# Reordering the closing down-projection matmuls of the last batch across the four row tiles, and the wait values derived from that order

A Trainium2 kernel in raw Bass, reviewed for correctness before it was run.

## The reference

~~~python
import numpy as np
import jax
import jax.numpy as jnp
def _softmax(x, axis=-1):
    return jax.nn.softmax(x, axis=axis)
def _gelu(x):
    return jax.nn.gelu(x, approximate=True)
def _silu(x):
    return jax.nn.silu(x)
def _sigmoid(x):
    return jax.nn.sigmoid(x)
def _layernorm(x, axis=-1, eps=1e-05):
    m = jnp.mean(x, axis=axis, keepdims=True)
    v = jnp.var(x, axis=axis, keepdims=True)
    return (x - m) / jnp.sqrt(v + eps)
def _scatter_add(tgt, idx, src, axis=0):
    return tgt.at[idx].add(src)
def _segment_sum(src, seg, n):
    return jax.ops.segment_sum(src, seg, n)
kernel_name = 'mk_flamingo_gated_d1_seqx_r4_6e7309'
def setup_inputs(seed: int=0):
    np.random.seed(seed)
    _w = jnp.asarray
    def _rec_inputs():
        import jax
        import jax.numpy as jnp
        _rk = jax.random.key(seed)
        x = -0.0005207 + 1.001 * jax.random.normal(jax.random.fold_in(_rk, 1), (4, 512, 512), jnp.float32)
        _lenS = 512 - jax.random.randint(jax.random.fold_in(_rk, 7), (4,), 0, max(1, 512 // 4) + 1, jnp.int32)
        _lenS2 = 512 - jax.random.randint(jax.random.fold_in(_rk, 8), (4,), 0, max(1, 512 // 4) + 1, jnp.int32)
        _ctx_2048P = jax.random.normal(jax.random.fold_in(_rk, 12), (4, 16, 512), jnp.float32)
        _ctx_2048c = jax.random.dirichlet(jax.random.fold_in(_rk, 512), 0.3 * jnp.ones((16,), jnp.float32), (4, 512))
        _ctx_2048t = jnp.einsum('bsk,bkd->bsd', _ctx_2048c, _ctx_2048P)
        _ctx_2048t = _ctx_2048t * jax.lax.rsqrt(jnp.mean(jnp.square(_ctx_2048t)) + 1e-12) * 0.953939
        ctx_2048 = -5.72187e-05 + 0.999849 * (_ctx_2048t + 0.3 * jax.random.normal(jax.random.fold_in(_rk, 612), (4, 512, 512), jnp.float32))
        _validS = jnp.arange(512)[None, :] < _lenS[:, None]
        _validS2 = jnp.arange(512)[None, :] < _lenS2[:, None]
        _causal = jnp.tril(jnp.ones((512, 512), dtype=bool))
        mask_BxSx4224_bf0 = jnp.logical_not(jnp.ones((4, 512, 1056), dtype=bool))
        _g = jax.random.normal(jax.random.fold_in(_rk, 9001), (2, 1), jnp.float32)
        _g = jnp.sign(_g) * jnp.maximum(jnp.abs(_g), 1.0) + (_g == 0) * 1.0
        g_xattn = _g[0]
        g_ffn = _g[1]
        return (x, ctx_2048, mask_BxSx4224_bf0, g_xattn, g_ffn)
    x, ctx_2048, mask_BxSx4224_bf0, g_xattn, g_ffn = _rec_inputs()
    def _L0_xattn_setup():
        import jax, jax.numpy as jnp
        import numpy as np
        import math
        DIM = 512
        B, Q_LEN, KV_LEN = (8, 128, 1024)
        key = jax.random.key(seed)
        ks = jax.random.split(key, 8)
        x = jax.random.normal(ks[0], (B, Q_LEN, DIM), dtype=jnp.float32)
        mask = jnp.zeros((B, Q_LEN, KV_LEN + Q_LEN), dtype=bool)
        k_cache = jax.random.normal(ks[1], (B, KV_LEN, DIM), dtype=jnp.float32)
        v_cache = jax.random.normal(ks[2], (B, KV_LEN, DIM), dtype=jnp.float32)
        scale = 1.0 / math.sqrt(DIM)
        wq = jax.random.normal(ks[3], (DIM, DIM), dtype=jnp.float32) * scale
        wk = jax.random.normal(ks[4], (DIM, DIM), dtype=jnp.float32) * scale
        wv = jax.random.normal(ks[5], (DIM, DIM), dtype=jnp.float32) * scale
        wo = jax.random.normal(ks[6], (DIM, DIM), dtype=jnp.float32) * scale
        return {'x': x, 'mask': mask, 'k_cache': k_cache, 'v_cache': v_cache, 'wq': wq, 'wk': wk, 'wv': wv, 'wo': wo}
    _L0_xattn_all = _L0_xattn_setup()
    _L0_xattn_in = {k: v for k, v in _L0_xattn_all.items() if k in ('wq', 'wk', 'wv', 'wo')}
    del _L0_xattn_all
    def _L0_ffn_setup():
        import jax, jax.numpy as jnp
        import numpy as np
        @jax.custom_vjp
        def ste_sign(x):
            return jnp.sign(x)
        def _ste_fwd(x):
            return (jnp.sign(x), None)
        def _ste_bwd(_, g):
            return (g,)
        ste_sign.defvjp(_ste_fwd, _ste_bwd)
        D_MODEL = 512
        D_HIDDEN = 2048
        key = jax.random.key(seed)
        k_x, k_up, k_dn = jax.random.split(key, 3)
        x = jax.random.normal(k_x, (2, 512, D_MODEL), dtype=jnp.float32)
        up_weight = jax.random.normal(k_up, (D_HIDDEN, D_MODEL), dtype=jnp.float32) * 0.02
        down_weight = jax.random.normal(k_dn, (D_MODEL, D_HIDDEN), dtype=jnp.float32) * 0.02
        up_scale = jnp.ones((D_HIDDEN,), dtype=jnp.float32)
        down_scale = jnp.ones((D_MODEL,), dtype=jnp.float32)
        output_scale = jnp.ones((1,), dtype=jnp.float32)
        return {'x': x, 'up_weight': up_weight, 'down_weight': down_weight, 'up_scale': up_scale, 'down_scale': down_scale, 'output_scale': output_scale}
    _L0_ffn_all = _L0_ffn_setup()
    _L0_ffn_in = {k: v for k, v in _L0_ffn_all.items() if k in ('up_weight', 'down_weight', 'up_scale', 'down_scale', 'output_scale')}
    del _L0_ffn_all
    return {'x': x, 'ctx_2048': ctx_2048, 'mask_BxSx4224_bf0': mask_BxSx4224_bf0, 'g_xattn': g_xattn, 'g_ffn': g_ffn, 'L0_xattn_wq': _L0_xattn_in['wq'], 'L0_xattn_wk': _L0_xattn_in['wk'], 'L0_xattn_wv': _L0_xattn_in['wv'], 'L0_xattn_wo': _L0_xattn_in['wo'], 'L0_ffn_up_weight': _L0_ffn_in['up_weight'], 'L0_ffn_down_weight': _L0_ffn_in['down_weight'], 'L0_ffn_up_scale': _L0_ffn_in['up_scale'], 'L0_ffn_down_scale': _L0_ffn_in['down_scale'], 'L0_ffn_output_scale': _L0_ffn_in['output_scale']}
def reference(x, ctx_2048, mask_BxSx4224_bf0, g_xattn, g_ffn, L0_xattn_wq, L0_xattn_wk, L0_xattn_wv, L0_xattn_wo, L0_ffn_up_weight, L0_ffn_down_weight, L0_ffn_up_scale, L0_ffn_down_scale, L0_ffn_output_scale):
    import jax
    import jax.numpy as jnp
    def _L0_xattn_ref(x, mask, k_cache, v_cache, wq, wk, wv, wo):
        import jax, jax.numpy as jnp
        import numpy as np
        import math
        DIM = 512
        B, Q_LEN, KV_LEN = (8, 128, 1024)
        q = jnp.einsum('bsd,ed->bse', x, wq)
        k_new = jnp.einsum('bsd,ed->bse', x, wk)
        v_new = jnp.einsum('bsd,ed->bse', x, wv)
        k = jnp.concatenate([k_cache, k_new], axis=1)
        v = jnp.concatenate([v_cache, v_new], axis=1)
        scale = 1.0 / math.sqrt(q.shape[-1])
        scores = jnp.einsum('bqd,bkd->bqk', q, k) * scale
        attn = jax.nn.softmax(scores, axis=-1)
        out = jnp.einsum('bqk,bkd->bqd', attn, v)
        return jnp.einsum('bqd,ed->bqe', out, wo)
    def _L0_ffn_ref(x, up_weight, down_weight, up_scale, down_scale, output_scale):
        import jax, jax.numpy as jnp
        import numpy as np
        @jax.custom_vjp
        def ste_sign(x):
            return jnp.sign(x)
        def _ste_fwd(x):
            return (jnp.sign(x), None)
        def _ste_bwd(_, g):
            return (g,)
        ste_sign.defvjp(_ste_fwd, _ste_bwd)
        D_MODEL = 512
        D_HIDDEN = 2048
        up_w = ste_sign(up_weight)
        down_w = ste_sign(down_weight)
        hidden = jnp.einsum('bsd,hd->bsh', x, up_w) * up_scale
        hidden = jax.nn.relu(hidden)
        out = jnp.einsum('bsh,dh->bsd', hidden, down_w) * down_scale
        return out * output_scale
    x = x + jnp.tanh(g_xattn[0]) * _L0_xattn_ref(_layernorm(x, axis=-1), mask_BxSx4224_bf0, ctx_2048, ctx_2048, L0_xattn_wq, L0_xattn_wk, L0_xattn_wv, L0_xattn_wo)
    x = x + jnp.tanh(g_ffn[0]) * _L0_ffn_ref(_layernorm(x, axis=-1), L0_ffn_up_weight, L0_ffn_down_weight, L0_ffn_up_scale, L0_ffn_down_scale, L0_ffn_output_scale)
    return x
_drawn_inputs = setup_inputs
def setup_inputs(seed=0):
    import zlib
    import numpy as np
    out = dict(_drawn_inputs(seed))
    spreads = {'L0_ffn_up_scale': (1.0, 0.2), 'L0_ffn_down_scale': (1.0, 0.2)}
    factors = {}
    for name, (base, spread) in spreads.items():
        noise = np.random.default_rng([zlib.crc32(name.encode()), seed]).standard_normal(out[name].shape)
        drawn = base * np.exp(spread * noise) if base else spread * noise
        out[name] = jnp.asarray(drawn.astype(out[name].dtype))
    for name, factor in factors.items():
        out[name] = (out[name] * factor).astype(out[name].dtype)
    return out
~~~

## The kernel before

This version passed the check below.

~~~python
from contextlib import ExitStack
import concourse.bass as bass
from concourse import mybir
F32 = mybir.dt.float32
F32R = mybir.dt.float32r
ALU = mybir.AluOpType
ACT = mybir.ActivationFunctionType
AX = mybir.AxisListType
P = 128
HI, LO = 0, 1
PASSES = ((HI, HI), (HI, LO), (LO, HI))
def gated_block(nc, x, ctx_kv, ctx_turned, g_xattn, g_ffn, wk, wq, wv, wo, ffn_w, up_scale, down_scale,
                output_scale, out):
    BATCH, ROWS, DIM = x.shape
    HC = ffn_w.shape[0]
    RT = ROWS // P
    DC = DIM // P
    KEYS = ctx_kv.shape[1] + ROWS
    KC = KEYS // P
    EPS = 1e-5
    SCALE = float(DIM) ** -0.5
    assert RT == 4 and DC == 4 and KC == 8 and HC == 16 and BATCH == 4
    W_K, W_Q, W_V, W_O = range(4)
    TURNS_BATCH = 2 * RT + RT
    TURNS_ALL = RT + TURNS_BATCH * BATCH
    PROJS_FIRST = 2 * DC
    PROJS_BATCH = 4 * 4
    PROJS_ALL = PROJS_FIRST + PROJS_BATCH * (BATCH - 1) + 2 * 4
    SPLIT = {W_K: 0, W_Q: DC, W_O: 2 * DC, W_V: 3 * DC}
    def turn0(b):
        return RT + TURNS_BATCH * b
    def proj0(b):
        return PROJS_FIRST + PROJS_BATCH * b
    row_tiles = "(r p) d -> p r d"
    x_v = x.rearrange("b (r p) d -> b p r d", p=P)
    ctx_v = ctx_kv.rearrange("b (r p) d -> b p r d", p=P)
    ctx_turned_v = ctx_turned.rearrange("b (c p) k -> b p c k", p=P)
    out_v = out.rearrange("b (r p) d -> p (b r) d", p=P)
    with ExitStack() as stack:
        def sb(name, shape, dt=F32):
            return stack.enter_context(nc.sbuf_tensor(name, shape, dt))
        def pb(name, shape):
            return stack.enter_context(nc.psum_tensor(name, shape, F32))
        def sem(name):
            return stack.enter_context(nc.semaphore(name))
        rows = sb("rows", [P, BATCH * RT, DIM])
        weights = sb("weights", [P, 4, 2, DC, DIM], F32R)
        four_x = sb("four_x", [P, 4, 2, DC, ROWS], F32R)
        xT, qT = four_x[:, 0], four_x[:, 1]
        ctx_side = four_x[:, 2]
        new_side = four_x[:, 3]
        probsT = sb("probsT", [P, 2, KC, ROWS], F32R)
        probs = sb("probs", [P, 2, KEYS])
        raw_ctx = sb("raw_ctx", [P, RT, DIM])
        raw_w = sb("raw_w", [P, 2, DIM])
        normed = sb("normed", [P, RT, DIM])
        out_gain = sb("out_gain", [P, DIM])
        ident = sb("ident", [P, P])
        hid_gain = sb("hid_gain", [P, HC])
        stats = sb("stats", [P, RT, 6])
        mean_var = sb("mean_var", [P, RT, 2])
        var_eps = sb("var_eps", [P, RT])
        minus_half = sb("minus_half", [P, RT])
        eps = sb("eps", [P, RT])
        rstd = sb("rstd", [P, RT])
        neg_max = sb("neg_max", [P, RT])
        row_sum = sb("row_sum", [P, RT])
        row_inv = sb("row_inv", [P, RT])
        row_gain = sb("row_gain", [P, RT])
        gates_raw = sb("gates_raw", [P, 3])
        gates = sb("gates", [P, 2])
        ffn_gain = sb("ffn_gain", [P, 1])
        raw_of = {W_K: rows[:, RT:2 * RT, :], W_Q: rows[:, 2 * RT:3 * RT, :], W_V: rows[:, 3 * RT:4 * RT, :],
                  W_O: probs[:, :, :].rearrange("p s (k n) -> p (s k) n", n=DIM)}
        signs = weights[:, :, :, :, :].rearrange("p w s c n -> p (w s c n)").rearrange(
            "p (j k n) -> p j k n", j=HC, k=2)
        hid = probs[:, :, :].rearrange("p s (k n) -> p (s k) n", n=ROWS)
        scaled = raw_ctx
        HR = 4
        hid_split = probsT[:, :, :, :].rearrange("p s k n -> p (s k) n").rearrange(
            "p (k s) n -> p k s n", s=2)
        score = [pb(f"score{i}", [P, 2, 512]) for i in range(2)]
        proj = pb("proj", [P, 2, 512])
        turn = pb("turn", [P, 2, 512])
        def wide(r):
            return score[r // 2][:, r % 2, :]
        def turn_bank(n):
            return wide(n) if n < RT else turn[:, n % 2, :]
        small_in, ctx_in, out_stored = map(sem, ("small_in", "ctx_in", "out_stored"))
        x0_in = [sem(f"x0_in{i}") for i in range(RT)]
        x_in = {b: sem(f"x_in{b}") for b in range(1, BATCH)}
        wk_in = [sem(f"wk_in{i}") for i in range(DC)]
        w_in = {w: sem(f"w_in{w}") for w in (W_Q, W_V, W_O)}
        signs_in = sem("signs_in")
        ident_zero, ident_ready, half_ready = map(sem, ("ident_zero", "ident_ready", "half_ready"))
        tanh_done, gain_done = sem("tanh_done"), sem("gain_done")
        w_hi, w_ready = sem("w_hi"), sem("w_ready")
        turned, turn_hi, turn_lo = map(sem, ("turned", "turn_hi", "turn_lo"))
        proj_done, proj_hi, proj_lo = map(sem, ("proj_done", "proj_hi", "proj_lo"))
        scored, max_done, exp_done = map(sem, ("scored", "max_done", "exp_done"))
        ctx_hi, ctx_ready = sem("ctx_hi"), sem("ctx_ready")
        stats_done, meanvar_done, eps_done, rstd_done, normed_done = map(sem, (
            "stats_done", "meanvar_done", "eps_done", "rstd_done", "normed_done"))
        inv_done, rowgain_done = sem("inv_done"), sem("rowgain_done")
        wo_done, attended = sem("wo_done"), sem("attended")
        signs_ready = sem("signs_ready")
        up_done, relu_done, hid_hi, hid_ready = map(sem, ("up_done", "relu_done", "hid_hi", "hid_ready"))
        down_done, acc_out, acc_scaled, out_ready = map(sem, ("down_done", "acc_out", "acc_scaled", "out_ready"))
        odd_scaled, pool_scaled, pool_out_ready = map(sem, ("odd_scaled", "pool_scaled", "pool_out_ready"))
        last_scaled = sem("last_scaled")
        LAST = RT * (BATCH - 1)
        LAST_DOWNS = [(j, r) for r in (0, 1) for j in (HC - 3, HC - 2)] + [(HC - 1, 0), (HC - 1, 1)] + [
            (j, r) for r in (2, 3) for j in (HC - 3, HC - 2, HC - 1)]
        def last_down(r):
            return RT * (HC * BATCH - 3) + LAST_DOWNS.index((HC - 1, r)) + 1
        LAST_POOL, LAST_DVE = 1, (0, 2, 3)
        def turned_split(b):
            return 2 * b
        def values_split(b):
            return 2 * b + 1
        block = stack.enter_context(nc.Block())
        @block.sync
        def _(sp):
            def load_signs(j):
                if j >= 1:
                    sp.wait_ge(signs_ready, j)
                sp.dma_start(raw_w[:, :, :], ffn_w[j]).then_inc(signs_in, 16)
            sp.dma_start(rows[:, 0, :], x_v[0, :, 0, :]).then_inc(x0_in[0], 16)
            sp.dma_start(rows[:, 1, :], x_v[0, :, 1, :]).then_inc(x0_in[1], 16)
            sp.dma_start(rows[:, 2, :], x_v[0, :, 2, :]).then_inc(x0_in[2], 16)
            sp.dma_start(rows[:, 3, :], x_v[0, :, 3, :]).then_inc(x0_in[3], 16)
            for e in range(1, DC):
                sp.dma_start(raw_of[W_K][:, e, :], wk[:, e].rearrange("p c n -> p (c n)")).then_inc(wk_in[e], 16)
            sp.dma_start(raw_of[W_Q], wq.rearrange("p e c n -> p e (c n)")).then_inc(w_in[W_Q], 16)
            sp.dma_start(raw_ctx[:, :, :], ctx_turned_v[0]).then_inc(ctx_in, 16)
            sp.dma_start(raw_of[W_O], wo.rearrange(row_tiles, p=P)).then_inc(w_in[W_O], 16)
            sp.dma_start(raw_of[W_V], wv.rearrange(row_tiles, p=P)).then_inc(w_in[W_V], 16)
            for i, g in enumerate((g_xattn, g_ffn, output_scale)):
                sp.dma_start(gates_raw[:, i:i + 1], g.rearrange("(a n) -> a n", a=1).broadcast_to([P, 1])
                             ).then_inc(small_in, 16)
            sp.dma_start(out_gain[:, :], down_scale.rearrange("(a n) -> a n", a=1).broadcast_to([P, DIM])
                         ).then_inc(small_in, 16)
            sp.dma_start(hid_gain[:, :], up_scale).then_inc(small_in, 16)
            load_signs(0)
            sp.wait_ge(w_ready, SPLIT[W_K] + DC)
            sp.dma_start(rows[:, RT:2 * RT, :], x_v[1]).then_inc(x_in[1], 16)
            sp.wait_ge(w_ready, SPLIT[W_Q] + DC)
            sp.dma_start(rows[:, 2 * RT:3 * RT, :], x_v[2]).then_inc(x_in[2], 16)
            sp.wait_ge(ctx_ready, turned_split(0) + 1)
            sp.dma_start(raw_ctx[:, :, :], ctx_v[0]).then_inc(ctx_in, 16)
            sp.wait_ge(w_ready, SPLIT[W_V] + DC)
            sp.dma_start(rows[:, 3 * RT:4 * RT, :], x_v[3]).then_inc(x_in[3], 16)
            for b in range(1, BATCH):
                sp.wait_ge(ctx_ready, values_split(b - 1) + 1)
                sp.dma_start(raw_ctx[:, :, :], ctx_turned_v[b]).then_inc(ctx_in, 16)
                sp.wait_ge(ctx_ready, turned_split(b) + 1)
                sp.dma_start(raw_ctx[:, :, :], ctx_v[b]).then_inc(ctx_in, 16)
            for j in range(1, HC):
                load_signs(j)
            for t in range(BATCH * RT - RT):
                sp.wait_ge(out_ready, t + 1)
                sp.dma_start(out_v[:, t, :], rows[:, t, :]).then_inc(out_stored, 16)
            for r in (0, 2, LAST_POOL, 3):
                if r == LAST_POOL:
                    sp.wait_ge(pool_out_ready, 1)
                else:
                    sp.wait_ge(out_ready, RT * (BATCH - 1) + LAST_DVE.index(r) + 1)
                sp.dma_start(out_v[:, LAST + r, :], rows[:, LAST + r, :]).then_inc(out_stored, 16)
            sp.wait_ge(out_stored, 16 * BATCH * RT)
        @block.gpsimd
        def _(pool):
            pool.memset(ident[:, :], 0.0).then_inc(ident_zero, 1)
            pool.memset(minus_half[:, :], -0.5).then_inc(half_ready, 1)
            pool.memset(eps[:, :], EPS).then_inc(half_ready, 1)
            pool.wait_ge(ident_zero, 1)
            pool.affine_select(out=ident[:, :], in_=ident[:, :], compare_op=ALU.not_equal, fill=1.0, base=0,
                               pattern=[[-1, P]], channel_multiplier=1).then_inc(ident_ready, 1)
            pool.wait_ge(half_ready, 2)
            def inverse_std(n):
                pool.wait_ge(meanvar_done, RT * n + RT)
                pool.tensor_tensor(var_eps[:, :], mean_var[:, :, 1], eps[:, :], ALU.add).then_inc(eps_done, 1)
                pool.wait_ge(eps_done, n + 1)
                pool.tensor_tensor(rstd[:, :], var_eps[:, :], minus_half[:, :], ALU.pow).then_inc(rstd_done, 1)
            def weight_low(w, i):
                pool.wait_ge(w_hi, SPLIT[w] + i + 1)
                pool.tensor_tensor(weights[:, w, LO, i, :], raw_of[w][:, i, :], weights[:, w, HI, i, :].bitcast(F32),
                                   ALU.subtract).then_inc(w_ready, 1)
            def context_low(n):
                pool.wait_ge(ctx_hi, n + 1)
                pool.tensor_tensor(ctx_side[:, LO], raw_ctx[:, :, :], ctx_side[:, HI].bitcast(F32),
                                   ALU.subtract).then_inc(ctx_ready, 1)
            weight_low(W_K, 0)
            inverse_std(0)
            pool.wait_ge(normed_done, RT)
            for i in range(1, DC):
                weight_low(W_K, i)
            for i in range(DC):
                weight_low(W_Q, i)
            context_low(turned_split(0))
            for i in range(DC):
                weight_low(W_O, i)
            for i in range(DC):
                weight_low(W_V, i)
            for b in range(BATCH):
                inverse_std(b + 1)
                context_low(values_split(b))
                if b + 1 < BATCH:
                    context_low(turned_split(b + 1))
            for n in range(BATCH + 1, 2 * BATCH):
                inverse_std(n)
            pool.wait_ge(acc_out, 2 * (BATCH - 1) + 1)
            pool.tensor_tensor(scaled[:, LAST_POOL, :], scaled[:, LAST_POOL, :], out_gain[:, :], ALU.mult
                               ).then_inc(pool_scaled, 1)
            pool.wait_ge(pool_scaled, 1)
            pool.tensor_tensor(rows[:, LAST + LAST_POOL, :], rows[:, LAST + LAST_POOL, :], scaled[:, LAST_POOL, :],
                               ALU.add).then_inc(pool_out_ready, 1)
        @block.tensor
        def _(pe):
            def turn_job(n, tiles):
                if n >= RT:
                    pe.wait_ge(turn_lo, n - 1)
                bank = turn_bank(n)
                for k, tile in enumerate(tiles):
                    last = pe.transpose(bank[:, k * P:(k + 1) * P], tile, ident[:, :])
                last.then_inc(turned, 1)
            def cols(src):
                return [src[:, k * P:(k + 1) * P] for k in range(4)]
            def product(bank, lhs, rhs, start, stop):
                for i, (l, r) in enumerate(PASSES):
                    last = pe.matmul(bank, lhs(l), rhs(r), start=start and i == 0, stop=stop and i == 2)
                return last
            def proj_job(n, terms):
                if n >= 2:
                    pe.wait_ge(proj_lo, n - 1)
                for i, (lhs, rhs) in enumerate(terms):
                    last = product(proj[:, n % 2, :], lhs, rhs, i == 0, i == len(terms) - 1)
                last.then_inc(proj_done, 1)
            def out_of(buf, c, lo, hi):
                return lambda s: buf[:, s, c, lo:hi]
            def feature_major(w, e):
                return [(out_of(weights[:, w], e, c * P, (c + 1) * P), out_of(xT, c, 0, ROWS)) for c in range(DC)]
            def v_terms(r):
                return [(out_of(xT, c, r * P, (r + 1) * P), out_of(weights[:, W_V], c, 0, DIM)) for c in range(DC)]
            def attn_terms(e):
                new = [(out_of(new_side, r, e * P, (e + 1) * P), out_of(probsT, DC + r, 0, ROWS)) for r in range(RT)]
                old = [(out_of(ctx_side, r, e * P, (e + 1) * P), out_of(probsT, r, 0, ROWS)) for r in range(RT)]
                return new, old
            def scores(b, t):
                if t >= 2:
                    pe.wait_ge(exp_done, RT * b + t - 1)
                if t == 0:
                    pe.wait_ge(ctx_ready, turned_split(b) + 1)
                for half, side in enumerate((ctx_side, new_side)):
                    for c in range(DC):
                        if t == 0 and half == 0:
                            pe.wait_ge(proj_lo, proj0(b) - DC + c + 1)
                        last = product(score[t % 2][:, half, :], out_of(qT, c, t * P, (t + 1) * P),
                                       out_of(side, c, 0, ROWS), c == 0, c == DC - 1)
                last.then_inc(scored, 1)
            def turn_probs(b, t):
                pe.wait_ge(exp_done, RT * b + t + 1)
                for half in range(2):
                    turn_job(turn0(b) + 2 * t + half, cols(probs[:, t % 2, half * 512:(half + 1) * 512]))
            def turn_next_rows(b, r):
                pe.wait_ge(normed_done, RT * (b + 1) + r + 1)
                turn_job(turn0(b) + 2 * RT + r, cols(normed[:, r, :]))
            def batch(b):
                last_batch = b + 1 == BATCH
                for t in range(RT):
                    scores(b, t)
                    if t >= 1:
                        turn_probs(b, t - 1)
                n = proj0(b)
                if b == 0:
                    pe.wait_ge(w_ready, SPLIT[W_V] + DC)
                proj_job(n, v_terms(0))
                proj_job(n + 1, v_terms(1))
                turn_probs(b, RT - 1)
                proj_job(n + 2, v_terms(2))
                proj_job(n + 3, v_terms(3))
                pe.wait_ge(turn_lo, turn0(b) + 2 * RT)
                for e in range(DC):
                    new, old = attn_terms(e)
                    pe.wait_ge(proj_lo, n + 4 + e - 1)
                    for i, (lhs, rhs) in enumerate(new):
                        if e == 0:
                            pe.wait_ge(proj_lo, n + i + 1)
                        product(proj[:, e % 2, :], lhs, rhs, i == 0, False)
                    if e == 0:
                        pe.wait_ge(ctx_ready, values_split(b) + 1)
                    for i, (lhs, rhs) in enumerate(old):
                        last = product(proj[:, e % 2, :], lhs, rhs, False, i == RT - 1)
                    last.then_inc(proj_done, 1)
                    if e in (1, 2):
                        turn_next_rows(b, 2 * (e - 1))
                        turn_next_rows(b, 2 * (e - 1) + 1)
                for c in range(DC):
                    pe.wait_ge(proj_lo, n + 4 + c + 1)
                    for r in range(RT):
                        if c == 0 and r in (0, 2):
                            pe.wait_ge(exp_done, RT * b + RT)
                        last = product(wide(r), out_of(qT, c, r * P, (r + 1) * P),
                                       out_of(weights[:, W_O], c, 0, DIM), c == 0, c == DC - 1)
                        if c == DC - 1:
                            last.then_inc(wo_done, 1)
                if not last_batch:
                    pe.wait_ge(turn_lo, turn0(b) + 3 * RT)
                    for e in range(DC):
                        proj_job(n + 8 + e, feature_major(W_K, e))
                    for e in range(DC):
                        proj_job(n + 12 + e, feature_major(W_Q, e))
                    pe.wait_ge(attended, RT * (b + 1))
            pe.wait_ge(ident_ready, 1)
            for r in range(RT):
                pe.wait_ge(normed_done, r + 1)
                turn_job(r, cols(normed[:, r, :]))
            pe.wait_ge(turn_lo, RT)
            for m, w in enumerate((W_K, W_Q)):
                for e in range(DC):
                    pe.wait_ge(w_ready, SPLIT[w] + e + 1)
                    proj_job(DC * m + e, feature_major(w, e))
            for b in range(BATCH):
                batch(b)
            def up(c, j):
                g = HC * c + j
                if c == 0:
                    pe.wait_ge(signs_ready, j + 1)
                if g < 2:
                    pe.wait_ge(proj_lo, PROJS_ALL)
                else:
                    pe.wait_ge(relu_done, g - 1)
                for k in range(DC):
                    for s in (HI, LO):
                        last = pe.matmul(proj[:, j % 2, :], signs[:, j, 0, k * P:(k + 1) * P], four_x[:, c, s, k, :],
                                         start=(k == 0 and s == HI), stop=(k == DC - 1 and s == LO))
                last.then_inc(up_done, 1)
            def down(c, j, tiles=range(RT)):
                g = HC * c + j
                pe.wait_ge(hid_ready, g + 1)
                for r in tiles:
                    if j == 0 and c == 0:
                        pe.wait_ge(attended, RT * (BATCH - 1) + r + 1)
                    elif j == 0:
                        pe.wait_ge(acc_out if r % 2 else acc_scaled, 2 * (c - 1) + r // 2 + 1)
                    for s in (HI, LO):
                        last = pe.matmul(wide(r), hid_split[:, j % HR, s, r * P:(r + 1) * P], signs[:, j, 1, :],
                                         start=(j == 0 and s == HI), stop=(j == HC - 1 and s == LO))
                    last.then_inc(down_done, 1)
            def turn_next_block(c, r):
                pe.wait_ge(normed_done, RT * (BATCH + c + 1) + r + 1)
                turn_job(TURNS_ALL + RT * c + r, cols(normed[:, r, :]))
            for c in range(BATCH):
                pe.wait_ge(turn_lo, TURNS_ALL + RT * c)
                for j in range(HC):
                    up(c, j)
                    if j >= 2 and not (c == BATCH - 1 and j == HC - 1):
                        down(c, j - 2)
                    elif j < 2 and c > 0:
                        down(c - 1, HC - 2 + j)
                    if c < BATCH - 1 and 8 <= j < 12:
                        turn_next_block(c, j - 8)
            for j, r in LAST_DOWNS:
                down(BATCH - 1, j, tiles=[r])
        @block.scalar
        def _(act):
            def four(bank):
                return bank.rearrange("p (k n) -> p k n", n=P)
            def weight_high(w, i):
                if w == W_K:
                    act.wait_ge(wk_in[i], 16)
                elif i == 0:
                    act.wait_ge(w_in[w], 16)
                act.activation(weights[:, w, HI, i, :], raw_of[w][:, i, :], ACT.Copy).then_inc(w_hi, 1)
            def context_high(n):
                act.wait_ge(ctx_in, 16 * (n + 1))
                act.activation(ctx_side[:, HI], raw_ctx[:, :, :], ACT.Copy).then_inc(ctx_hi, 1)
            def turn_out(n, dst):
                act.wait_ge(turned, n + 1)
                act.activation(dst, four(turn_bank(n)), ACT.Copy).then_inc(turn_hi, 1)
            def proj_out(n, dst, scale=1.0):
                act.wait_ge(proj_done, n + 1)
                act.activation(dst, proj[:, n % 2, :], ACT.Copy, scale=scale).then_inc(proj_hi, 1)
            def exponentials(b, t):
                act.wait_ge(max_done, RT * b + t + 1)
                act.activation(probs[:, t % 2, :], score[t % 2][:, :, :].rearrange("p a n -> p (a n)"), ACT.Exp,
                               bias=neg_max[:, t:t + 1], accum_out=row_sum[:, t:t + 1]).then_inc(exp_done, 1)
            def probs_out(b, t):
                for half in range(2):
                    turn_out(turn0(b) + 2 * t + half, probsT[:, HI, 4 * half:4 * half + 4, t * P:(t + 1) * P])
            def take_signs(j):
                act.wait_ge(signs_in, 16 * (j + 1))
                act.activation(signs[:, j], raw_w[:, :, :], ACT.Sign).then_inc(signs_ready, 1)
            def rows_out(n, r, dst):
                turn_out(n, dst[:, HI, :, r * P:(r + 1) * P])
            def batch(b):
                last_batch = b + 1 == BATCH
                n, m = turn0(b), proj0(b)
                if b == 0:
                    act.wait_ge(w_ready, SPLIT[W_O] + DC)
                for t in range(RT):
                    exponentials(b, t)
                    if t >= 1:
                        probs_out(b, t - 1)
                    if last_batch:
                        take_signs(t)
                context_high(values_split(b))
                proj_out(m, new_side[:, HI, 0, :])
                proj_out(m + 1, new_side[:, HI, 1, :])
                probs_out(b, RT - 1)
                if last_batch:
                    take_signs(4)
                proj_out(m + 2, new_side[:, HI, 2, :])
                proj_out(m + 3, new_side[:, HI, 3, :])
                if last_batch:
                    take_signs(5)
                for e in range(DC):
                    proj_out(m + 4 + e, qT[:, HI, e, :])
                    if e in (1, 2):
                        for r in (2 * e - 2, 2 * e - 1):
                            rows_out(n + 2 * RT + r, r, xT)
                    if last_batch:
                        take_signs(6 + e)
                if last_batch:
                    take_signs(10)
                    take_signs(11)
                    act.wait_ge(wo_done, RT * BATCH)
                    return
                context_high(turned_split(b + 1))
                for e in range(DC):
                    proj_out(m + 8 + e, new_side[:, HI, e, :])
                for e in range(DC):
                    proj_out(m + 12 + e, qT[:, HI, e, :], SCALE)
            def first_k(e):
                proj_out(e, new_side[:, HI, e, :])
            def first_q(e):
                proj_out(DC + e, qT[:, HI, e, :], SCALE)
            act.dma_start(raw_of[W_K][:, 0, :], wk[:, 0].rearrange("p c n -> p (c n)")).then_inc(wk_in[0], 16)
            weight_high(W_K, 0)
            weight_high(W_K, 1)
            for r in range(RT):
                rows_out(r, r, xT)
            weight_high(W_K, 2)
            weight_high(W_K, 3)
            first_k(0)
            weight_high(W_Q, 0)
            weight_high(W_Q, 1)
            first_k(1)
            weight_high(W_Q, 2)
            weight_high(W_Q, 3)
            first_k(2)
            context_high(turned_split(0))
            first_k(3)
            weight_high(W_O, 0)
            weight_high(W_O, 1)
            first_q(0)
            weight_high(W_O, 2)
            weight_high(W_O, 3)
            first_q(1)
            weight_high(W_V, 0)
            weight_high(W_V, 1)
            first_q(2)
            weight_high(W_V, 2)
            weight_high(W_V, 3)
            first_q(3)
            act.wait_ge(small_in, 16 * 5)
            act.activation(gates[:, :], gates_raw[:, 0:2], ACT.Tanh).then_inc(tanh_done, 1)
            for b in range(BATCH):
                batch(b)
            def relu(c, j):
                g = HC * c + j
                if g >= HR:
                    act.wait_ge(hid_ready, g - HR + 1)
                act.wait_ge(up_done, g + 1)
                act.activation(hid[:, j % HR, :], proj[:, j % 2, :], ACT.Relu,
                               scale=hid_gain[:, j:j + 1]).then_inc(relu_done, 1)
            def accumulator_out(c, r):
                act.wait_ge(down_done, RT * (HC * c + HC - 1) + r + 1)
                act.activation(scaled[:, r, :], wide(r), ACT.Copy).then_inc(acc_out, 1)
            for c in range(BATCH):
                for j in range(HC):
                    relu(c, j)
                    if c == 0 and j < 4:
                        take_signs(12 + j)
                    if c > 0 and j == 1:
                        accumulator_out(c - 1, 1)
                        accumulator_out(c - 1, 3)
                    if c < BATCH - 1 and 8 <= j < 12:
                        rows_out(TURNS_ALL + RT * c + j - 8, j - 8, four_x[:, c + 1])
            act.wait_ge(down_done, last_down(LAST_POOL))
            act.activation(scaled[:, LAST_POOL, :], wide(LAST_POOL), ACT.Copy).then_inc(acc_out, 1)
        @block.vector
        def _(dve):
            def four(bank):
                return bank.rearrange("p (k n) -> p k n", n=P)
            def turn_out(n, dst):
                dve.wait_ge(turn_hi, n + 1)
                dve.tensor_tensor(dst(LO), four(turn_bank(n)), dst(HI).bitcast(F32), ALU.subtract
                                  ).then_inc(turn_lo, 1)
            def proj_out(n, dst, scale=None):
                dve.wait_ge(proj_hi, n + 1)
                if scale is None:
                    dve.tensor_tensor(dst(LO), proj[:, n % 2, :], dst(HI).bitcast(F32), ALU.subtract
                                      ).then_inc(proj_lo, 1)
                else:
                    dve.scalar_tensor_tensor(dst(LO), proj[:, n % 2, :], scale, dst(HI).bitcast(F32),
                                             ALU.mult, ALU.subtract).then_inc(proj_lo, 1)
            def chunk(buf, c):
                return lambda s: buf[:, s, c, :]
            def part(buf, r):
                return lambda s: buf[:, s, :, r * P:(r + 1) * P]
            def maxima(b, t):
                dve.wait_ge(scored, RT * b + t + 1)
                dve.reduce_max(neg_max[:, t:t + 1], score[t % 2][:, :, :].rearrange("p a n -> p (a n)"),
                               AX.X, negate=True).then_inc(max_done, 1)
            def probs_out(b, t):
                for half in range(2):
                    turn_out(turn0(b) + 2 * t + half,
                             lambda s, half=half: probsT[:, s, 4 * half:4 * half + 4, t * P:(t + 1) * P])
            def norm_stats(tile0):
                for r in range(RT):
                    dve.bn_stats(stats[:, r, :], rows[:, tile0 + r, :]).then_inc(stats_done, 1)
            def norm_moments(n):
                dve.wait_ge(stats_done, RT * n + RT)
                for r in range(RT):
                    dve.bn_aggr(mean_var[:, r, :], stats[:, r, :]).then_inc(meanvar_done, 1)
            def norm_rows(n, tile0):
                dve.wait_ge(rstd_done, n + 1)
                for r in range(RT):
                    dve.tensor_scalar(normed[:, r, :], rows[:, tile0 + r, :], mean_var[:, r, 0:1], rstd[:, r:r + 1],
                                      ALU.subtract, ALU.mult).then_inc(normed_done, 1)
            def batch(b):
                last_batch = b + 1 == BATCH
                next_tile0 = 0 if last_batch else RT * (b + 1)
                n, m = turn0(b), proj0(b)
                maxima(b, 0)
                maxima(b, 1)
                probs_out(b, 0)
                if not last_batch:
                    dve.wait_ge(x_in[b + 1], 16)
                norm_stats(next_tile0)
                maxima(b, 2)
                norm_moments(b + 1)
                probs_out(b, 1)
                norm_rows(b + 1, next_tile0)
                maxima(b, 3)
                probs_out(b, 2)
                proj_out(m, chunk(new_side, 0))
                proj_out(m + 1, chunk(new_side, 1))
                probs_out(b, 3)
                proj_out(m + 2, chunk(new_side, 2))
                proj_out(m + 3, chunk(new_side, 3))
                dve.wait_ge(exp_done, RT * b + RT)
                dve.reciprocal(row_inv[:, :], row_sum[:, :]).then_inc(inv_done, 1)
                dve.wait_ge(inv_done, b + 1)
                dve.tensor_scalar(row_gain[:, :], row_inv[:, :], gates[:, 0:1], None, ALU.mult
                                  ).then_inc(rowgain_done, 1)
                for e in range(DC):
                    proj_out(m + 4 + e, chunk(qT, e))
                    if e in (1, 2):
                        for r in (2 * e - 2, 2 * e - 1):
                            turn_out(n + 2 * RT + r, part(xT, r))
                dve.wait_ge(rowgain_done, b + 1)
                for r in range(RT):
                    dve.wait_ge(wo_done, RT * b + r + 1)
                    mine = rows[:, RT * b + r, :]
                    dve.scalar_tensor_tensor(mine, wide(r), row_gain[:, r:r + 1], mine, ALU.mult, ALU.add
                                             ).then_inc(attended, 1)
                if last_batch:
                    return
                for e in range(DC):
                    proj_out(m + 8 + e, chunk(new_side, e))
                for e in range(DC):
                    proj_out(m + 12 + e, chunk(qT, e), SCALE)
            for r in range(RT):
                dve.wait_ge(x0_in[r], 16)
                dve.bn_stats(stats[:, r, :], rows[:, r, :]).then_inc(stats_done, 1)
            norm_moments(0)
            norm_rows(0, 0)
            for r in range(RT):
                turn_out(r, part(xT, r))
            for e in range(DC):
                proj_out(e, chunk(new_side, e))
            for e in range(DC):
                proj_out(DC + e, chunk(qT, e), SCALE)
            dve.wait_ge(tanh_done, 1)
            dve.tensor_tensor(ffn_gain[:, :], gates[:, 1:2], gates_raw[:, 2:3], ALU.mult).then_inc(gain_done, 1)
            dve.wait_ge(gain_done, 1)
            dve.tensor_scalar(out_gain[:, :], out_gain[:, :], ffn_gain[:, 0:1], None, ALU.mult
                              ).then_inc(gain_done, 1)
            for b in range(BATCH):
                batch(b)
            def split_hidden(c, j):
                g = HC * c + j
                slot = hid_split[:, j % HR]
                dve.wait_ge(relu_done, g + 1)
                if g >= HR:
                    dve.wait_ge(down_done, RT * (g - HR + 1))
                dve.tensor_copy(slot[:, HI, :], hid[:, j % HR, :]).then_inc(hid_hi, 1)
                dve.wait_ge(hid_hi, g + 1)
                dve.tensor_tensor(slot[:, LO, :], hid[:, j % HR, :], slot[:, HI, :].bitcast(F32), ALU.subtract
                                  ).then_inc(hid_ready, 1)
            def scale_even(c, r):
                dve.wait_ge(down_done, RT * (HC * c + HC - 1) + r + 1)
                dve.tensor_tensor(scaled[:, r, :], wide(r), out_gain[:, :], ALU.mult).then_inc(acc_scaled, 1)
            def scale_odd(c, r):
                dve.wait_ge(acc_out, 2 * c + r // 2 + 1)
                dve.tensor_tensor(scaled[:, r, :], scaled[:, r, :], out_gain[:, :], ALU.mult).then_inc(odd_scaled, 1)
            def add_rows(c, r, scaled_sem):
                dve.wait_ge(scaled_sem, 2 * c + r // 2 + 1)
                mine = rows[:, RT * c + r, :]
                dve.tensor_tensor(mine, mine, scaled[:, r, :], ALU.add).then_inc(out_ready, 1)
            for c in range(BATCH):
                for j in range(HC):
                    if c < BATCH - 1 and j == 5:
                        norm_moments(BATCH + c + 1)
                    split_hidden(c, j)
                    if c > 0 and j == 1:
                        scale_even(c - 1, 0)
                        scale_even(c - 1, 2)
                    if c > 0 and j == 2:
                        add_rows(c - 1, 0, acc_scaled)
                        scale_odd(c - 1, 1)
                        add_rows(c - 1, 1, odd_scaled)
                    if c > 0 and j == 3:
                        add_rows(c - 1, 2, acc_scaled)
                        scale_odd(c - 1, 3)
                        add_rows(c - 1, 3, odd_scaled)
                    if c < BATCH - 1 and j == 4:
                        norm_stats(RT * c + RT)
                    if c < BATCH - 1 and j == 6:
                        norm_rows(BATCH + c + 1, RT * c + RT)
                    if c < BATCH - 1 and 8 <= j < 12:
                        turn_out(TURNS_ALL + RT * c + j - 8, part(four_x[:, c + 1], j - 8))
            for r in LAST_DVE:
                dve.wait_ge(down_done, last_down(r))
                dve.tensor_tensor(scaled[:, r, :], wide(r), out_gain[:, :], ALU.mult).then_inc(last_scaled, 1)
                dve.wait_ge(last_scaled, LAST_DVE.index(r) + 1)
                mine = rows[:, LAST + r, :]
                dve.tensor_tensor(mine, mine, scaled[:, r, :], ALU.add).then_inc(out_ready, 1)
def laid_out(inputs):
    import numpy as _np
    p = 128
    def given(name):
        return _np.ascontiguousarray(inputs[name])
    def by_columns(w):
        d = w.shape[0] // p
        return _np.ascontiguousarray(w.reshape(d, p, d, p).transpose(3, 0, 2, 1))
    up, down = given('L0_ffn_up_weight'), given('L0_ffn_down_weight')
    hc, dc = up.shape[0] // p, up.shape[1] // p
    up_laid = up.reshape(hc, p, dc, p).transpose(0, 3, 2, 1).reshape(hc, p, 1, dc * p)
    down_laid = down.T.reshape(hc, p, 1, down.shape[0])
    return {
        'x': given('x'),
        'ctx': given('ctx_2048'),
        'ctx_turned': _np.ascontiguousarray(given('ctx_2048').transpose(0, 2, 1)),
        'g_xattn': given('g_xattn'),
        'g_ffn': given('g_ffn'),
        'wk': by_columns(given('L0_xattn_wk')),
        'wq': by_columns(given('L0_xattn_wq')),
        'wv': _np.ascontiguousarray(given('L0_xattn_wv').T),
        'wo': _np.ascontiguousarray(given('L0_xattn_wo').T),
        'ffn_w': _np.ascontiguousarray(_np.concatenate([up_laid, down_laid], axis=2)),
        'up_scale': _np.ascontiguousarray(given('L0_ffn_up_scale').reshape(hc, p).T),
        'down_scale': given('L0_ffn_down_scale'),
        'output_scale': given('L0_ffn_output_scale'),
    }
def kernel(**inputs):
    from concourse import bacc as _bacc
    from concourse import mybir as _mybir
    from concourse.bass_utils import run_bass_kernel_spmd as _run
    nc = _bacc.Bacc("TRN2", target_bir_lowering=False, num_devices=1, dynamic_dma_scratch_size=256)
    arrays, args = {}, []
    for name, a in laid_out(inputs).items():
        arrays[f"in_{name}"] = a
        args.append(nc.dram_tensor(f"in_{name}", a.shape, _mybir.dt.from_np(a.dtype), kind="ExternalInput").ap())
    shape = inputs['x'].shape
    args.append(nc.dram_tensor("result", tuple(shape), _mybir.dt.float32, kind="ExternalOutput").ap())
    gated_block(nc, *args)
    r = _run(nc, [arrays], core_ids=[0])
    return r.results[0]["result"]
~~~

## The change

The last three hidden chunks of the last batch are run tile by tile so that finished accumulators can be drained while the PE is still working on others. The new order does chunks 13 and 14 for row tiles 0, 1 and 2 first, then chunk 15 for those three tiles, then all three chunks for tile 3. This gives the ReLU and hi/lo split of chunk 15 two more matmul pairs to hide behind before the PE needs it. The drain thresholds follow automatically, because `last_down` looks positions up in `LAST_DOWNS`.

~~~diff
--- before.py
+++ after.py
@@ -108,10 +108,10 @@
         down_done, acc_out, acc_scaled, out_ready = map(sem, ("down_done", "acc_out", "acc_scaled", "out_ready"))
         odd_scaled, pool_scaled, pool_out_ready = map(sem, ("odd_scaled", "pool_scaled", "pool_out_ready"))
         last_scaled = sem("last_scaled")
         LAST = RT * (BATCH - 1)
-        LAST_DOWNS = [(j, r) for r in (0, 1) for j in (HC - 3, HC - 2)] + [(HC - 1, 0), (HC - 1, 1)] + [
-            (j, r) for r in (2, 3) for j in (HC - 3, HC - 2, HC - 1)]
+        LAST_DOWNS = [(j, r) for r in (0, 1, 2) for j in (HC - 3, HC - 2)] + [(HC - 1, 0), (HC - 1, 1), (HC - 1, 2)] + [
+            (j, 3) for j in (HC - 3, HC - 2, HC - 1)]
         def last_down(r):
             return RT * (HC * BATCH - 3) + LAST_DOWNS.index((HC - 1, r)) + 1
         LAST_POOL, LAST_DVE = 1, (0, 2, 3)
         def turned_split(b):
~~~

## The check

The check is the build for the chip, then a run in the instruction-level simulator with its race detector on. The run must end, and the outputs must be finite and agree with the reference within bounds. The ways it can end:

A. it passes
B. a data race: two accesses to the same memory (SBUF, PSUM or DRAM) that nothing orders, a PSUM bank conflict among them
C. a semaphore race: a wait that different increments can meet, or an increment or clear that is not ordered with a wait and can change what the wait sees
D. deadlock or hang: instructions wait on each other for ever, whether the build finds the cycle, the simulator stops, or the run times out
E. NaN or inf turns up in an output or on the way
F. wrong values: finite, but they differ from the reference by more than the check allows
G. a read of memory that was never written or still holds another tile's data, or an access out of bounds
H. the build refuses the kernel: no space, an operand or instruction that the hardware rules do not allow, or a check of the builder such as low-precision accumulation
I. the chip stops the program with an error

## The review, before the run

The change touches only the list `LAST_DOWNS`. Two places use it: the PE loop `for j, r in LAST_DOWNS: down(BATCH - 1, j, tiles=[r])` and the thresholds from `last_down(r)`.

**Coverage.** In the main loop at c = 3, `down(c, j - 2)` runs for j = 2..14, so chunks 0..12 are done. The tail must supply (13, 14, 15) × four tiles, which is 12 entries. The new list has 6 + 3 + 3 = 12, each pair once. Within every tile the order is still 13, 14, 15, so `stop=(j == HC - 1 and s == LO)` falls on that tile's last matmul. The floating-point order per accumulator is unchanged.

**`down_done` counts.** Before the tail the PE has made 4 × 61 = 244 increments, which equals `RT * (HC * BATCH - 3)`. The new positions are:
- (15,0) is index 6, so the threshold is 251.
- (15,1) is index 7, so the threshold is 252.
- (15,2) is index 8, so the threshold is 253.
- (15,3) is index 11, so the threshold is 256.

Only the PE increments `down_done`, each time on the last matmul of an entry, and matmuls complete in order. Each threshold therefore means exactly that its tile is finished. The old values 249 and 250 are not hard-coded anywhere.

**Other waits on `down_done`.** `split_hidden` waits for `RT * (g - HR + 1)`. Its largest value is at g = 63, where it is 240. That is reached before the tail, so no intermediate tail count is interpreted as a whole chunk. `scale_even` stops at c − 1 = 2, which needs at most 191.

**Deadlock.** The tail needs `hid_ready` of 62, 63 and 64.
- Chunk 15's split needs `relu_done` 64, which needs `up(3, 15)`. The PE issues that before the tail.
- `up(3, 15)` needs `relu_done` 62, and `relu(3, 15)` needs `hid_ready` 60. Neither depends on a tail increment.
- The drains ascend: the DVE waits 251, 253, 256 in `LAST_DVE` order, and ACT waits 252.

**Hidden slots.** Chunks 13, 14 and 15 sit in slots 1, 2 and 3 of `hid_split`. No later chunk exists to overwrite them, so holding 13 and 14 until tile 3 is safe. `signs` is not written again either.

**PSUM banks.** `wide(0..3)` are four separate banks.
- The DVE reads tile 0 after 251 while the PE writes tiles 1, 2 or 3.
- ACT reads tile 1 after 252 while the PE is on tile 2 or 3.
- The DVE reads tile 2 after 253 while the PE is on tile 3 only.

No tile gets a matmul after its own threshold. Several accumulation groups are open at once, but in different banks. `start` fires only at j = 0, so no written-bits are cleared in the tail. The Trainium skill's PSUM page confines a clear to one bank.

**SBUF reuse.** ACT writes `scaled[:, 1, :]` after 252. The earlier DVE use in `add_rows(2, 1, odd_scaled)` precedes the DVE's `hid_ready` 64, which the PE waits for before (15,0) and (15,1). That chain is as strong as before. The Pool add into `rows[:, LAST + 1, :]` follows through `acc_out` = 2 × 3 + 1 = 7: six earlier ACT copies plus this one.

**Stores.** SP takes tiles 0, 2, 1, 3. The `out_ready` thresholds are 13, 14 and 15 from `LAST_DVE`, and tile 1 uses `pool_out_ready`. Neither changes. The final wait of 16 × 16 matches 16 stores.

**Shapes, dtypes, initial contents.** No operand, tile or buffer changes.

The place that deserves least trust is `last_down`, since a threshold reached one entry early would let a drain read an unfinished bank. The numbers above close it, because the same list drives both issue order and index.

Chances: A 96%, B 1.5%, C 0.5%, D 0.5%, E 0.2%, F 0.6%, G 0.2%, H 0.3%, I 0.2%.

Forecast: A.

## The result

The version passed the check.

## An earlier try

An earlier version of this change failed with a data race:

~~~text
PsumBankConflict: PSUM bank conflict (core 0): DVE READ(score1) and the earlier PE WRITE(score1) both use PSUM bank 3, partitions 0-31, and nothing orders them: the earlier instruction is PE instruction #2822 and engine DVE is only synchronized with PE instructions through #2816. Two engines may not access one 2048-byte PSUM bank within the same 32-partition quadrant at the same time, reads included and whether or not their bytes overlap (here partitions 0-127 on PE and 0-127 on DVE): the bank is one single-ported RAM per partition and the hardware does not arbitrate. On trn2 the NEFF runs to completion and NRT reports TRAINIUM_NC_ERROR_TYPE_PSUM_COLLISION (NRT_EXEC_COMPLETED_WITH_ERR, code 1004), a colliding read can return corrupted data and a colliding Activation or DVE write is mostly dropped; measured for every pairing of a PE write, an Activation read or write and a DVE read or write in one block, clean across quadrants and across banks. Order the two with a semaphore wait, or put them on different banks. (neuron-cc's scheduler fences such pairs, in a pass concourse does not run; Tile serializes the accesses to each PSUM bank.)
[cut]
~~~

From that version to this one:

~~~diff
--- before.py
+++ after.py
@@ -109,14 +109,11 @@
         odd_scaled, pool_scaled, pool_out_ready = map(sem, ("odd_scaled", "pool_scaled", "pool_out_ready"))
         last_scaled = sem("last_scaled")
         LAST = RT * (BATCH - 1)
-        LAST_DOWNS = [(HC - 3, 0), (HC - 2, 0), (HC - 3, 1), (HC - 2, 1), (HC - 3, 2), (HC - 1, 0), (HC - 1, 1),
-                      (HC - 2, 2), (HC - 1, 2)]
-        LAST_HALVES = [slice(0, DIM // 2), slice(DIM // 2, DIM)]
+        LAST_DOWNS = [(j, r) for r in (0, 1, 2) for j in (HC - 3, HC - 2)] + [(HC - 1, 0), (HC - 1, 1), (HC - 1, 2)] + [
+            (j, 3) for j in (HC - 3, HC - 2, HC - 1)]
         def last_down(r):
             return RT * (HC * BATCH - 3) + LAST_DOWNS.index((HC - 1, r)) + 1
-        def last_half(h):
-            return RT * (HC * BATCH - 3) + len(LAST_DOWNS) + h + 1
-        LAST_POOL, LAST_DVE = 1, (0, 2)
+        LAST_POOL, LAST_DVE = 1, (0, 2, 3)
         def turned_split(b):
             return 2 * b
         def values_split(b):
@@ -163,16 +160,13 @@
             for t in range(BATCH * RT - RT):
                 sp.wait_ge(out_ready, t + 1)
                 sp.dma_start(out_v[:, t, :], rows[:, t, :]).then_inc(out_stored, 16)
-            for r in (0, 2, LAST_POOL):
+            for r in (0, 2, LAST_POOL, 3):
                 if r == LAST_POOL:
                     sp.wait_ge(pool_out_ready, 1)
                 else:
                     sp.wait_ge(out_ready, RT * (BATCH - 1) + LAST_DVE.index(r) + 1)
                 sp.dma_start(out_v[:, LAST + r, :], rows[:, LAST + r, :]).then_inc(out_stored, 16)
-            for h, cut in enumerate(LAST_HALVES):
-                sp.wait_ge(out_ready, RT * (BATCH - 1) + len(LAST_DVE) + h + 1)
-                sp.dma_start(out_v[:, LAST + RT - 1, cut], rows[:, LAST + RT - 1, cut]).then_inc(out_stored, 16)
-            sp.wait_ge(out_stored, 16 * (BATCH * RT + 1))
+            sp.wait_ge(out_stored, 16 * BATCH * RT)
         @block.gpsimd
         def _(pool):
             pool.memset(ident[:, :], 0.0).then_inc(ident_zero, 1)
@@ -367,12 +361,6 @@
                         turn_next_block(c, j - 8)
             for j, r in LAST_DOWNS:
                 down(BATCH - 1, j, tiles=[r])
-            for h, cut in enumerate(LAST_HALVES):
-                for j in (HC - 3, HC - 2, HC - 1):
-                    for s in (HI, LO):
-                        last = pe.matmul(wide(RT - 1)[:, cut], hid_split[:, j % HR, s, (RT - 1) * P:RT * P],
-                                         signs[:, j, 1, cut], start=False, stop=(h == 1 and j == HC - 1 and s == LO))
-                last.then_inc(down_done, 1)
         @block.scalar
         def _(act):
             def four(bank):
@@ -649,13 +637,6 @@
                 dve.wait_ge(last_scaled, LAST_DVE.index(r) + 1)
                 mine = rows[:, LAST + r, :]
                 dve.tensor_tensor(mine, mine, scaled[:, r, :], ALU.add).then_inc(out_ready, 1)
-            for h, cut in enumerate(LAST_HALVES):
-                dve.wait_ge(down_done, last_half(h))
-                dve.tensor_tensor(scaled[:, RT - 1, cut], wide(RT - 1)[:, cut], out_gain[:, cut], ALU.mult
-                                  ).then_inc(last_scaled, 1)
-                dve.wait_ge(last_scaled, len(LAST_DVE) + h + 1)
-                mine = rows[:, LAST + RT - 1, cut]
-                dve.tensor_tensor(mine, mine, scaled[:, RT - 1, cut], ALU.add).then_inc(out_ready, 1)
 def laid_out(inputs):
     import numpy as _np
     p = 128
~~~

## Why

The change moves four of the twelve `down` calls in the tail and two of the four drain thresholds. It holds for two reasons. Each drain waits for its own tile's last matmul, and no drained tile shares a PSUM bank with matmuls that are still to run.

**Counts.** Before the tail the PE has run 61 chunks of four tiles, so `down_done` has 244 increments. That matches `RT * (HC * BATCH - 3)`. In the new list (15,0), (15,1), (15,2) and (15,3) stand at indices 6, 7, 8 and 11. Their thresholds are 251, 252, 253 and 256. The old list gave 249, 250, 253 and 256, so only tiles 0 and 1 moved.

The DVE and ACT take these values from `LAST_DOWNS.index((HC - 1, r))`, the same list the PE walks. A literal 249 left on the DVE would have been met after (13,2), two entries before (15,0) completes. Nothing would then have ordered the DVE's read of bank `wide(0)` with the PE's write to it (not run).

**Banks.** `wide(r)` is `score[r // 2][:, r % 2, :]`, 512 fp32 columns, so each tile has a bank to itself. Past 251 the PE writes only tiles 1, 2 and 3. Past 252 it writes only 2 and 3, past 253 only 3, and past 256 nothing.

**What the earlier try decides.** That version cut tile 3 into column halves. Its DVE read half 0 after `last_half(0)` = 254, while the PE went on to `wide(RT - 1)[:, cut]` for half 1. Both halves lie in one bank.

The tool reported score1 in "PSUM bank 3". Taking `score0` as banks 0 and 1, that is `wide(3)`. Its numbers fit: each half is three chunks times two passes, six matmuls, and #2822 is six past #2816. So #2816 fits the last matmul of half 0 and #2822 the last of half 1.

In the present version tile 3 has one threshold, 256. The DVE reads the whole bank only after the PE's last matmul.

**Hidden slots and deadlock.** Chunks 13, 14 and 15 occupy slots 1, 2 and 3 of `hid_split`, and nothing is written there afterwards. The split of chunk 15 waits for 240 on `down_done`, which covers chunk 11, the earlier user of slot 3. That wait is met before the tail. `up(3, 15)` stands before the tail in PE code and needs `relu_done` 62, so no wait of the PE in the tail depends on a tail increment.

**Accumulation.** Each tile still receives chunks 13, 14 and 15 in that order. `start` is false throughout the tail, and `stop` falls on each tile's last matmul.

**Not settled.** No timing is shown, so whether the two extra entries ahead of (15,0) hide any latency is open. The earlier try also ordered tiles 0 to 2 differently. Its printed message concerns the halved tile, the rest of the output is cut, and no run of that list with an unhalved tile 3 is shown.

## On a chip

No run on a chip is shown. The thresholds rest on matmuls completing in program order, which the Trainium skill's "TensorE: Matmul & The Clock Gate" states, and on the code's one bank per tile. Whether the new order shortens the tail depends on relative engine speeds, which nothing shown measures.

## The review in hindsight

The forecast was right. The step that decided it was recomputing all four thresholds against the 244 increments made before the tail, then following the PE bank by bank to "No tile gets a matmul after its own threshold." That is the property the earlier try broke: half of tile 3 was drained with nothing to order that read against the PE's write of the other half of its bank. The review reached it without reference to that try.

One small gap: among other users of `down_done` the review lists `split_hidden` and `scale_even` but omits ACT's `accumulator_out(c - 1, 3)`, whose largest wait is 192. That is also below 244, so the conclusion stands.

## What to carry to other kernels

When matmuls that share one counting semaphore are reordered, recompute every threshold on that semaphore and check that nothing after it writes the bank being drained until the drain has finished. Deriving thresholds from the list that drives the issue order keeps the two in step, as long as the base count is right and each entry increments once; the banks still need their own check. Splitting a PSUM tile by columns within one bank to drain it early does not separate the engines: as the earlier try's message says, two engines may not access one bank in the same quadrant at once, whether or not their bytes overlap.
